# A change to a kernel

A Trainium2 kernel in Tile for eight cores. Each change is traced through the code before it is run; then its result is given, and at the end why.

## The inputs

From the reference program:

~~~python
kernel_name = 'mk_adaln_d1_jaxref_r8_597daf'
~~~

The reference program's inputs, by name, type and shape, before any split over the cores:

~~~text
L0_attn_x: bfloat16 [4, 512, 128]
L0_attn_emb_weight: bfloat16 [32, 16]
L0_attn_qkv_w: bfloat16 [3072, 128]
L0_attn_o_w: bfloat16 [128, 1024]
L0_ffn_router_w: bfloat16 [160, 128]
L0_ffn_expert_bias: bfloat16 [160]
L0_ffn_w_gate: bfloat16 [160, 64, 128]
L0_ffn_w_down: bfloat16 [160, 128, 64]
L0_ffn_w_gate_shared: bfloat16 [64, 128]
L0_ffn_w_down_shared: bfloat16 [128, 64]
L0_c: bfloat16 [4, 128]
L0_wmod: bfloat16 [128, 768]
~~~

## The kernel

This version passes the check below. Lines that stand in the diff are not repeated here, as marked.

~~~python
import numpy as np
import ml_dtypes
from concourse import mybir
import concourse.bass as bass
BF = mybir.dt.bfloat16
F32 = mybir.dt.float32
I32 = mybir.dt.int32
AF = mybir.ActivationFunctionType
OP = mybir.AluOpType
AX = mybir.AxisListType
OKSUM = 128 * 32 + 16 * 512
LOWS = [0, 1, 2, 3, 4, 5, 6, 7, 8, 12, 16, 23, 32, 46, 64, 91]
def input_shard_spec():
    return {
        "L0_attn_x": (("core_a", "core_b"), None, None),
        "L0_c": (("core_a", "core_b"), None),
    }
def _bucket(rel):
    a = abs(rel)
    b = max(k for k in range(16) if LOWS[k] <= a)
    return b + (16 if rel > 0 else 0)
def _bias_select():
    d = np.zeros((2, 32, 512), np.float32)
    for half, s in ((0, 1), (1, -1)):
        far = 31 if s > 0 else 15
        for n in range(511):
            d[half, _bucket(s * (255 - n)), n] += 1.0
            d[half, far, n] -= 1.0
    return d
def kernel(tc, ins, outs):
    nc = tc.nc
    bf16 = ml_dtypes.bfloat16
    eye = np.eye(128, dtype=np.float32)
    c_sel = nc.inline_tensor(_bias_select().astype(bf16), name="c_sel")
    c_perm = nc.inline_tensor(np.stack([np.concatenate([eye[::-1], eye], 1), np.concatenate([eye, eye[::-1]], 1)]).astype(bf16), name="c_perm")
    c_eye = nc.inline_tensor(eye.astype(bf16), name="c_eye")
    c_eye32 = nc.inline_tensor(eye, name="c_eye32")
    x = ins["L0_attn_x"]
    cv = ins["L0_c"]
    wmod = ins["L0_wmod"]
    qkv = ins["L0_attn_qkv_w"]
    o_w = ins["L0_attn_o_w"]
    emb = ins["L0_attn_emb_weight"]
    rw = ins["L0_ffn_router_w"]
    eb = ins["L0_ffn_expert_bias"]
    wg = ins["L0_ffn_w_gate"].rearrange("e i h -> (e i) h")
    wd = ins["L0_ffn_w_down"]
    wgs = ins["L0_ffn_w_gate_shared"]
# ... lines 49 to 61 stand in the diff
        pa = st_a.enter_context(tc.psum_pool(name="pa", bufs=4))
        wup = cst.tile([128, 512], BF, name="wup")
        nc.vector.memset(wup[:], 0.0)
        pe_half = nc.tensor.snap(nc.tensor.partition_id() % 2)
        xt = cst.tile([128, 4, 128], BF, name="xt")
# ... lines 67 to 73 stand in the diff
        nc.gpsimd.dma_start(out=em[:], in_=emb[:, :])
        p_half = nc.gpsimd.snap(nc.gpsimd.partition_id() % 2)
        perm = cst.tile([128, 256], BF, name="perm")
        nc.gpsimd.dma_start(out=perm[:], in_=c_perm[bass.ds(p_half, 1), :, :].rearrange("o p f -> p (o f)"))
        wm = cst.tile([128, 768], BF, name="wm")
        nc.sync.dma_start(out=wm[:], in_=wmod[:, :])
        wq = cst.tile([128, 3072], BF, name="wq")
        for j in range(3):
            nc.sync.dma_start_transpose(out=wq[:, 1024 * j:1024 * j + 1024].unsqueeze(1), in_=qkv[1024 * j:1024 * j + 1024, :])
        wgT = cst.tile([128, 10240], BF, name="wgT")
        wdD = cst.tile([128, 20480], BF, name="wdD")
        owT = cst.tile([128, 8, 128], BF, name="owT")
        rwT = cst.tile([128, 160], BF, name="rwT")
        wgsT = cst.tile([128, 64], BF, name="wgsT")
        xres = cst.tile([128, 2, 128], BF, name="xres")
        def fuse_wd(eng, k):
            o = 1 if k >= 8 else 0
            blk = wdD[64:128, 2048 * k:2048 * k + 2048].rearrange("p (k r) -> p k r", r=256)
            eng.tensor_copy(blk[:, :, o:o + 128], blk[:, :, o + 127:o + 255])
        def wd_ap(p):
            c = 256 * p + (1 if p >= 64 else 0)
            return wdD[:, c:c + 128]
        def warm(pool, tag, n):
            wps = pool.tile([128, 512], F32, name="wps", tag=tag)
            for _ in range(n):
# ... lines 99 to 109 stand in the diff
        nc.vector.memset(V[:, :, :, 64:65], 1.0)
        cex = cst.tile([128, 1], F32, name="cex")
        crec = cst.tile([128, 1], F32, name="crec")
# ... lines 113 to 122 stand in the diff
        rs1 = cst.tile([128, 4], F32, name="rs1")
        xn = cst.tile([128, 4, 128], BF, name="xn")
        hT = cst.tile([128, 512], BF, name="hT")
        hTq = cst.tile([128, 256], BF, name="hTq")
        warm(pa, "pa", 3)
        e_ps = pa.tile([16, 512], F32, name="e_ps", tag="pa")
        nc.tensor.matmul(e_ps[:], lhsT=em[:], rhs=sel[:, bass.ds(pe_half, 1), :].rearrange("p o f -> p (o f)"), start=True, stop=True)
        warm(pa, "pa", 3)
        e_sb = cst.tile([16, 512], BF, name="e_sb")
        nc.scalar.activation(cex[:], cT[:], AF.Exp, scale=-1.0)
        nc.scalar.activation(e_sb[:], e_ps[:], AF.Exp)
        nc.gpsimd.dma_start(out=e_dram[:, :], in_=e_sb[:])
        nc.vector.bn_stats(st1[:, 0, :], xt[:, 0, :])
        nc.vector.tensor_scalar(cex[:], cex[:], 1.0, None, OP.add)
        nc.vector.bn_stats(st1[:, 1, :], xt[:, 1, :])
        nc.vector.reciprocal(crec[:], cex[:])
        nc.vector.bn_stats(st1[:, 2, :], xt[:, 2, :])
# ... lines 140 to 150 stand in the diff
                nc.tensor.matmul(modc_ps[:, n:n + 1], lhsT=wm[:, 128 * j:128 * j + 128], rhs=schl[:, z:z + 1], start=(z == 0), stop=(z == 1))
        warm(pa, "pa", 1)
        nmr = cst.tile([128, 1], F32, name="nmr")
        nc.vector.tensor_scalar(nmr[:], mv1[:, 3, 0:1], rs1[:, 3:4], -1.0, OP.mult, OP.mult)
        for a in range(3):
            nc.vector.tensor_scalar(xn[:, a, :], xt[:, a, :], mv1[:, a, 0:1], rs1[:, a:a + 1], OP.subtract, OP.mult)
        nc.scalar.activation(xn[:, 3, :], xt[:, 3, :], AF.Identity, scale=rs1[:, 3:4], bias=nmr[:])
        nc.vector.tensor_add(modc[:], modc_ps[:], madd[:])
        hq_ps = pa.tile([128, 256], F32, name="hq_ps", tag="pa")
        h_ps = [pa.tile([128, 256], F32, name=f"h_ps{z}", tag="pa") for z in range(2)]
        for a in range(4):
            xa = xn[:, bass.ds(pe_half * (3 - 2 * a) + a, 1), :].rearrange("p o d -> p (o d)")
            if a < 2:
                nc.tensor.matmul(hq_ps[:, 128 * a:128 * a + 128], lhsT=xa, rhs=perm[:, 128:256], start=True, stop=True)
            nc.tensor.matmul(h_ps[a // 2][:, 128 * (a % 2):128 * (a % 2) + 128], lhsT=xa, rhs=perm[:, 0:128], start=True, stop=True)
        warm(big, "big", 2)
# ... lines 167 to 177 stand in the diff
        nc.sync.dma_start(out=idn32[:], in_=c_eye32[:, :])
        ebias = cst.tile([1, 160], BF, name="ebias")
# ... lines 180 to 280 stand in the diff
        selx = cst.tile([32, 32, 64], BF, name="selx")
# ... lines 282 to 559 stand in the diff
                            nc.vector.tensor_add(sf[:, 128 * a:128 * a + 128], sf[:, 128 * a:128 * a + 128], B[:, o:o + 128])
                        mxr = wrk.tile([128, 1], F32, name="mxr")
# ... lines 562 to 568 stand in the diff
                        for a in range(4):
                            nc.tensor.transpose(tp_ps[:, 128 * a:128 * a + 128], pf[:, 128 * a:128 * a + 128], idn[:])
                        nc.vector.tensor_copy(pf[:, 512:1024], tp_ps[:])
# ... lines 572 to 587 stand in the diff
~~~

## The check

Each version is built for the chip and then run in the instruction-level simulator with its race detector on. The run must end, and the outputs must be finite and agree with the reference within bounds. A version can fail by a data race, a semaphore race, a deadlock, NaN or inf, wrong values, a read of memory that it has not written, or a refusal by the build. The simulator fills memory that was never written with NaN and refuses most reads of bytes that still belong to an earlier tile. Tile gives a tile its slot at its first write; tiles of one tag take their slots in the order in which the code first writes them, while other ready work may be reordered; a deadlock over slots is found when the kernel is built. The race detector takes semaphore waits and drains, with what follows from them, as order. Queue order serves between TensorE's matmuls and transposes, except in the row-tile case below; on another engine it does not order a compute instruction's write after an earlier compute instruction's read, whatever the distance. It also counts as data races, when nothing orders them, two engines on one PSUM bank and 32-partition quadrant, reads included; two matmuls from different row tiles of one tiling mode into one bank and quadrant; and two Pool instructions in which different Q7 cores both read or both write the same 16 partitions, the cores being counted from each operand's start partition. A wait on an engine's compute instruction covers its earlier compute instructions. Most reads of SBUF or PSUM bytes last written under another tensor's name are refused, padding included.

## Change 1, to the kernel above

~~~diff
--- before.py
+++ after.py
@@ -49,13 +49,15 @@
     wds = ins["L0_ffn_w_down_shared"]
     b_dram = nc.dram_tensor("b_scr", [16, 512], F32)
     e_dram = nc.dram_tensor("e_scr", [16, 512], BF)
-    c_dram = nc.dram_tensor("c_scr", [128, 256], BF)
+    c_dram = [nc.dram_tensor(f"c_scr{t}", [128, 128], BF) for t in range(2)]
     from contextlib import ExitStack
     ET = mybir.EngineType
     with ExitStack() as st:
         cst = st.enter_context(tc.sbuf_pool(name="cst", bufs=1))
-        wrk = st.enter_context(tc.sbuf_pool(name="wrk", bufs=2))
-        rng = st.enter_context(tc.sbuf_pool(name="rng", bufs=14))
+        wrk = st.enter_context(tc.sbuf_pool(name="wrk", bufs=3))
+        prg = st.enter_context(tc.sbuf_pool(name="prg", bufs=5))
+        srg = st.enter_context(tc.sbuf_pool(name="srg", bufs=20))
+        crg = st.enter_context(tc.sbuf_pool(name="crg", bufs=3))
         big = st.enter_context(tc.psum_pool(name="big", bufs=2))
         st.enter_context(tc.manual_schedule(engines={ET.PE, ET.Activation, ET.DVE, ET.Pool, ET.SP}))
         st_a = ExitStack()
@@ -67,7 +69,7 @@
         nc.sync.dma_start(out=xt[:], in_=x[0].rearrange("(a p) d -> p a d", p=128))
         cT = cst.tile([128, 1], BF, name="cT")
         nc.scalar.dma_start(out=cT[:], in_=cv.rearrange("o d -> d o"))
-        nc.scalar.preload_act_table_set("natural_log_exp_and_others")
+        nc.scalar.preload_act_table_set("exp_and_others")
         sel = cst.tile([32, 2, 512], BF, name="sel")
         nc.gpsimd.dma_start(out=sel[:], in_=c_sel.rearrange("o p f -> p o f"))
         em = cst.tile([32, 16], BF, name="em")
@@ -99,11 +101,11 @@
                 nc.tensor.matmul(wps[:], lhsT=wup[:, 0:128], rhs=wup[:], start=True, stop=True)
         one_k = cst.tile([1, 128], BF, name="one_k")
         one_c = cst.tile([128, 1], F32, name="one_c")
-        eps = cst.tile([128, 1], F32, name="eps")
         madd = cst.tile([128, 4], F32, name="madd")
         V = cst.tile([128, 4, 16, 65], BF, name="V")
-        nc.vector.memset(eps[:], 1e-5)
         nc.vector.memset(one_k[:], 1.0)
+        nhalf = cst.tile([128, 4], F32, name="nhalf")
+        nc.vector.memset(nhalf[:], -0.5)
         nc.vector.memset(one_c[:], 1.0)
         nc.vector.memset(madd[:], 0.0)
         nc.vector.memset(madd[:, 1::2], 1.0)
@@ -113,10 +115,8 @@
         sc32 = cst.tile([128, 1], F32, name="sc32")
         schl = cst.tile([128, 2], BF, name="schl")
         schl_b = cst.tile([128, 2, 128], BF, name="schl_b")
-        modg = cst.tile([128, 2, 128], F32, name="modg")
         gsgn = cst.tile([128, 2, 128], F32, name="gsgn")
         gate = cst.tile([128, 2, 128], F32, name="gate")
-        gmag = cst.tile([128, 2, 128], F32, name="gmag")
         modc = cst.tile([128, 4], F32, name="modc")
         st1 = cst.tile([128, 4, 6], F32, name="st1")
         mv1 = cst.tile([128, 4, 2], F32, name="mv1")
@@ -140,11 +140,11 @@
         nc.vector.tensor_mul(sc32[:], cT[:], crec[:])
         nc.vector.bn_stats(st1[:, 3, :], xt[:, 3, :])
         nc.vector.tensor_copy(schl[:, 0:1], sc32[:])
+        nc.vector.tensor_sub(schl[:, 1:2], sc32[:], schl[:, 0:1])
         for a in range(4):
             nc.vector.bn_aggr(mv1[:, a, :], st1[:, a, :])
-        nc.vector.tensor_sub(schl[:, 1:2], sc32[:], schl[:, 0:1])
-        nc.scalar.activation(rs1[:], mv1[:, :, 1], AF.Ln, bias=eps[:])
-        nc.scalar.activation(rs1[:], rs1[:], AF.Exp, scale=-0.5)
+        nc.gpsimd.tensor_scalar(rs1[:], mv1[:, :, 1], 1e-5, None, OP.add)
+        nc.gpsimd.tensor_tensor(rs1[:], rs1[:], nhalf[:], OP.pow)
         modc_ps = pa.tile([128, 4], F32, name="modc_ps", tag="pa")
         for n, j in enumerate((0, 1, 3, 4)):
             for z in range(2):
@@ -167,11 +167,6 @@
         nc.scalar.activation(hTq[:], hq_ps[:], AF.Identity, scale=modc[:, 1:2], bias=modc[:, 0:1])
         for z in range(2):
             nc.vector.tensor_scalar(hT[:, 256 * z:256 * z + 256], h_ps[z][:], modc[:, 1:2], modc[:, 0:1], OP.mult, OP.add)
-        E = cst.tile([128, 16, 384], BF, name="E")
-        base = e_dram[:, :]
-        for g in range(4):
-            src = bass.AP(base.tensor, 4 * g * 512, [[1, 128], [512, 4], [1, 384]])
-            nc.sync.dma_start(out=E[:, 4 * g:4 * g + 4, :], in_=src)
         idn = cst.tile([128, 128], BF, name="idn")
         nc.sync.dma_start(out=idn[:], in_=c_eye[:, :])
         idn32 = cst.tile([128, 128], F32, name="idn32")
@@ -180,101 +175,97 @@
         nc.sync.dma_start(out=ebias[:], in_=eb[:].unsqueeze(0))
         wds_n = cst.tile([128, 64], BF, name="wds_n")
         nc.sync.dma_start(out=wds_n[:], in_=wds[:, :])
-        s_half = nc.sync.snap(nc.sync.partition_id() % 2)
-        nc.sync.dma_start(out=xres[:], in_=x[0, bass.ds(s_half * 256, 256), :].rearrange("(p t) d -> p t d", t=2))
         nc.sync.dma_start_transpose(out=owT[:], in_=o_w[:, :])
         nc.sync.dma_start_transpose(out=rwT[:].unsqueeze(1), in_=rw[:, :])
         nc.sync.dma_start_transpose(out=wgsT[:].unsqueeze(1), in_=wgs[:, :])
+        s_half = nc.sync.snap(nc.sync.partition_id() % 2)
+        E = cst.tile([128, 16, 384], BF, name="E")
+        base = e_dram[:, :]
+        for g in range(4):
+            src = bass.AP(base.tensor, 4 * g * 512, [[1, 128], [512, 4], [1, 384]])
+            nc.sync.dma_start(out=E[:, 4 * g:4 * g + 4, :], in_=src)
         for q in range(4):
             nc.sync.dma_start_transpose(out=wgT[:, 2560 * q:2560 * q + 2560].unsqueeze(1), in_=wg[2560 * q:2560 * q + 2560, :])
+        for t in range(2):
+            nc.sync.dma_start(out=xres[:, t, :], in_=x[0, bass.ds(s_half * (384 - 256 * t) + 128 * t, 128), :])
         wd_flat = wd[:, :, :]
-        WCH = [0, 32, 64, 96, 128, 160]
-        for q in range(5):
-            r0 = 128 * WCH[q] - (q == 4)
-            nr = 128 * (WCH[q + 1] - WCH[q])
+        def load_wd(q):
+            r0 = 4096 * q - (q == 4)
             nc.sync.dma_start_transpose(
-                out=wdD[:, 128 * WCH[q]:128 * WCH[q + 1]].unsqueeze(1),
-                in_=bass.AP(wd_flat.tensor, 64 * r0, [[64, nr], [1, 128]]))
+                out=wdD[:, 4096 * q:4096 * q + 4096].unsqueeze(1),
+                in_=bass.AP(wd_flat.tensor, 64 * r0, [[64, 4096], [1, 128]]))
+        load_wd(0)
+        load_wd(1)
         QT = cst.tile([128, 8, 256], BF, name="QT")
         KT = cst.tile([128, 8, 512], BF, name="KT")
-        aT = cst.tile([128, 8, 256], BF, name="aT")
+        aT = cst.tile([128, 8, 2, 128], BF, name="aT")
         rec = cst.tile([128, 8, 2, 2, 1], F32, name="rec")
-        Pt, Av, As, Tp = {}, {}, {}, {}
+        Pt, Av, As, Tp, Sp = {}, {}, {}, {}, {}
+        ORD = [(1, 0, 2, 3), (2, 1, 0, 3)]
         def evac(eng, out, in_):
             if eng is nc.scalar:
                 nc.scalar.activation(out, in_, AF.Copy)
             else:
                 eng.tensor_copy(out, in_)
-        Qp = {}
         def proj_q(p, eng=nc.vector):
             q_ps = pa.tile([128, 256], F32, name="q_ps", tag="pa")
             nc.tensor.matmul(q_ps[:], lhsT=wq[:, 128 * p:128 * p + 128], rhs=hTq[:], start=True, stop=True)
-            Qp[p] = q_ps
-            if eng is not None:
-                evac(eng, QT[:, p, :], q_ps[:])
+            evac(eng, QT[:, p, :], q_ps[:])
         def proj_k(p):
-            if p == 0:
-                for z in range(2):
-                    k_ps = pa.tile([128, 256], F32, name="k_ps", tag="pa")
-                    nc.tensor.matmul(k_ps[:], lhsT=wq[:, 1024:1152], rhs=hT[:, 256 * z:256 * z + 256], start=True, stop=True)
-                    nc.vector.tensor_copy(KT[:, 0, 256 * z:256 * z + 256], k_ps[:])
-                    if z == 0:
-                        scores(0, 0)
-                return
             k_ps = pa.tile([128, 512], F32, name="k_ps", tag="pa")
             nc.tensor.matmul(k_ps[:], lhsT=wq[:, 1024 + 128 * p:1024 + 128 * p + 128], rhs=hT[:], start=True, stop=True)
             nc.vector.tensor_copy(KT[:, p, :], k_ps[:])
-        def proj_v(a, g, pool, tag, eng):
-            v_ps = pool.tile([128, 8, 64], F32, name="v_ps", tag=tag)
+        def proj_v(a, g, eng):
+            v_ps = pa.tile([128, 8, 64], F32, name="v_ps", tag="pa")
             nc.tensor.matmul(v_ps[:], lhsT=hT[:, 128 * a:128 * a + 128], rhs=wq[:, 2048 + 512 * g:2048 + 512 * g + 512], start=True, stop=True)
-            if eng is nc.scalar:
-                nc.scalar.activation(V[:, a, 8 * g:8 * g + 8, 0:64], v_ps[:], AF.Copy)
-            else:
-                eng.tensor_copy(V[:, a, 8 * g:8 * g + 8, 0:64], v_ps[:])
-        def scores(p, c):
-            if c == 0:
-                Pt[p] = rng.tile([128, 2, 4, 256], BF, name="P", tag="r4")
-            s_ps = big.tile([128, 2, 2, 256], F32, name="s_ps", tag="big")
-            for a in range(2):
-                ka = 2 * c + a
+            evac(eng, V[:, a, 8 * g:8 * g + 8, 0:64], v_ps[:])
+        def scores(i, slots=range(4)):
+            t, p = divmod(i, 8)
+            if i not in Sp:
+                Sp[i] = big.tile([128, 2, 4, 128], F32, name="s_ps", tag="big")
+                Pt[i] = prg.tile([128, 2, 4, 128], BF, name="P", tag="p2")
+            for s_ in slots:
+                ka = ORD[t][s_]
                 for h in range(2):
                     nc.tensor.matmul(
-                        s_ps[:, h, a, :],
+                        Sp[i][:, h, s_, :],
                         lhsT=KT[64 * h:64 * h + 64, p, 128 * ka:128 * ka + 128],
-                        rhs=QT[64 * h:64 * h + 64, p, :], start=True, stop=True)
-            nc.scalar.activation(Pt[p][:, :, 2 * c:2 * c + 2, :], s_ps[:], AF.Exp, scale=0.125)
-        def emul0(p):
-            P = Pt[p]
-            Eb = E[:, 2 * p:2 * p + 2, :]
-            nc.gpsimd.tensor_mul(P[:, :, 1, :], P[:, :, 1, :], Eb[:, :, 0:256])
-            nc.vector.tensor_mul(P[:, :, 0, :], P[:, :, 0, :], Eb[:, :, 128:384])
-        def emul2(p):
-            P = Pt[p]
-            nc.vector.tensor_mul(P[:, :, 2, 128:256], P[:, :, 2, 128:256], E[:, 2 * p:2 * p + 2, 0:128])
-        def av_mm(p):
-            P = Pt[p]
-            av = pa.tile([128, 2, 2, 65], F32, name="av", tag="pa")
-            Av[p] = av
-            for qt in range(2):
-                for h in range(2):
-                    for n, a in enumerate((3, 0, 2, 1)):
-                        nc.tensor.matmul(av[:, qt, h, :], lhsT=P[:, h, a, 128 * qt:128 * qt + 128], rhs=V[:, a, 2 * p + h, :], start=(n == 0), stop=(n == 3))
-        def norm(p):
-            av = Av[p]
-            nc.vector.reciprocal(rec[:, p], av[:, :, :, 64:65])
-            As[p] = wrk.tile([128, 2, 2, 64], BF, name="a_sb")
-            nc.vector.tensor_mul(As[p][:], av[:, :, :, 0:64], rec[:, p].to_broadcast([128, 2, 2, 64]))
-        def transp_mm(p, a_sb, pool=None):
+                        rhs=QT[64 * h:64 * h + 64, p, 128 * t:128 * t + 128], start=True, stop=True)
+        def expo(i, a=0, b=4):
+            nc.scalar.activation(Pt[i][:, :, a:b, :], Sp[i][:, :, a:b, :], AF.Exp, scale=0.125)
+        def emul(i):
+            t, p = divmod(i, 8)
+            P = Pt[i]
+            Eb = E[:, 2 * p:2 * p + 2, :].rearrange("p h (s q) -> p h s q", q=128)
+            if t == 0:
+                nc.gpsimd.tensor_mul(P[:, :, 0:2, :], P[:, :, 0:2, :], Eb[:, :, 0:2, :])
+            else:
+                nc.gpsimd.tensor_mul(P[:, :, 0, :], P[:, :, 0, :], Eb[:, :, 0, :])
+                nc.vector.tensor_mul(P[:, :, 1:3, :], P[:, :, 1:3, :], Eb[:, :, 1:3, :])
+        def av_mm(i):
+            t, p = divmod(i, 8)
+            P = Pt[i]
+            av = pa.tile([128, 2, 65], F32, name="av", tag="pa")
+            Av[i] = av
+            for h in range(2):
+                for n, s_ in enumerate((3, 2, 1, 0)):
+                    nc.tensor.matmul(av[:, h, :], lhsT=P[:, h, s_, :], rhs=V[:, ORD[t][s_], 2 * p + h, :], start=(n == 0), stop=(n == 3))
+        def norm(i):
+            t, p = divmod(i, 8)
+            av = Av[i]
+            nc.vector.reciprocal(rec[:, p, t], av[:, :, 64:65])
+            As[i] = wrk.tile([128, 2, 64], BF, name="a_sb")
+            nc.vector.tensor_mul(As[i][:], av[:, :, 0:64], rec[:, p, t].to_broadcast([128, 2, 64]))
+        def transp_mm(i, a_sb, pool=None):
             if pool is None:
-                t_ps = pa.tile([128, 256], F32, name="t_ps", tag="pa")
+                t_ps = pa.tile([128, 128], F32, name="t_ps", tag="pa")
             else:
-                t_ps = pool.tile([128, 256], F32, name="t_ps", tag="ps")
-            for i in range(2):
-                src = a_sb[:, bass.ds(pe_half * (1 - 2 * i) + i, 1), :, :].rearrange("p o h d -> p (o h d)")
-                nc.tensor.matmul(t_ps[:, 128 * i:128 * i + 128], lhsT=src, rhs=perm[:, 128:256], start=True, stop=True)
-            Tp[p] = t_ps
-        def transp_evac(p, eng):
-            evac(eng, aT[:, p, :], Tp[p][:])
+                t_ps = pool.tile([128, 128], F32, name="t_ps", tag="ps")
+            nc.tensor.matmul(t_ps[:], lhsT=a_sb[:].rearrange("p h d -> p (h d)"), rhs=perm[:, 128:256], start=True, stop=True)
+            Tp[i] = t_ps
+        def transp_evac(i, eng):
+            t, p = divmod(i, 8)
+            evac(eng, aT[:, p, t, :], Tp[i][:])
         rga = cst.tile([128, 128], F32, name="rga")
         xdg = cst.tile([128, 2, 128], F32, name="xdg")
         rw32 = cst.tile([128, 160], F32, name="rw32")
@@ -282,278 +273,291 @@
         wdsT = cst.tile([64, 128], BF, name="wdsT")
         cntE = cst.tile([16, 1], F32, name="cntE")
         ejk = cst.tile([16, 512], BF, name="ejk")
+        lok = cst.tile([128, 32], F32, name="lok")
+        cnt = cst.tile([128, 1], F32, name="cnt")
+        okf = cst.tile([1, 1], I32, name="okf")
+        att, xps, lgp, cbp, acc, Su, Ct = {}, {}, {}, {}, {}, {}, {}
+        def gates():
+            modg_ps = pa.tile([128, 2, 128], F32, name="modg_ps", tag="pa")
+            for n, j in enumerate((2, 5)):
+                for z in range(2):
+                    nc.tensor.matmul(modg_ps[:, n, :], lhsT=schl_b[:, z, :], rhs=wm[:, 128 * j:128 * j + 128], start=(z == 0), stop=(z == 1))
+            nc.vector.tensor_scalar(gsgn[:], modg_ps[:], 0.0, -0.5, OP.is_ge, OP.add)
+            nc.vector.tensor_copy(gate[:], modg_ps[:])
+            nc.vector.scalar_tensor_tensor(gate[:], gate[:], -1.0, gate[:], OP.mult, OP.max)
+            nc.vector.scalar_tensor_tensor(gate[:], gate[:], 0.5, gsgn[:], OP.max, OP.mult)
         def aside(i):
-            if i == 0:
-                nc.gpsimd.tensor_copy(schl_b[:], schl[:].unsqueeze(2).to_broadcast([128, 2, 128]))
-                modg_ps = pa.tile([128, 2, 128], F32, name="modg_ps", tag="pa")
-                for n, j in enumerate((2, 5)):
-                    for z in range(2):
-                        nc.tensor.matmul(modg_ps[:, n, :], lhsT=schl_b[:, z, :], rhs=wm[:, 128 * j:128 * j + 128], start=(z == 0), stop=(z == 1))
-                nc.scalar.activation(modg[:], modg_ps[:], AF.Copy)
             if i == 1:
-                nc.gpsimd.tensor_scalar(gsgn[:], modg[:], 0.0, 2.0, OP.is_ge, OP.mult)
-            if i == 2:
-                nc.gpsimd.tensor_scalar(gsgn[:], gsgn[:], -1.0, None, OP.add)
-            if i == 3:
-                nc.gpsimd.tensor_mul(gmag[:], modg[:], gsgn[:])
-            if i == 4:
-                nc.gpsimd.tensor_scalar(gmag[:], gmag[:], 0.25, None, OP.max)
-            if i == 5:
-                nc.scalar.activation(rga[:], gmag[:, 0, :], AF.Ln)
-                nc.scalar.activation(rga[:], rga[:], AF.Exp, scale=-1.0)
-                nc.gpsimd.tensor_mul(gate[:], gmag[:], gsgn[:])
+                gates()
+            if i == 9:
                 nc.gpsimd.tensor_copy(rw32[:], rwT[:])
-            if i == 6:
-                nc.gpsimd.tensor_mul(rga[:], rga[:], gsgn[:, 0, :])
-                nc.gpsimd.tensor_mul(xdg[:], xres[:], rga[:].unsqueeze(1).to_broadcast([128, 2, 128]))
                 ds_ps = pa.tile([64, 128], BF, name="ds_ps", tag="pa")
                 nc.tensor.transpose(ds_ps[:], wds_n[:], idn[:])
                 nc.vector.tensor_copy(wdsT[:], ds_ps[:])
-                nc.vector.tensor_scalar(ejk[:], e_sb[:], 1e-10, None, OP.is_ge)
-                nc.vector.scalar_tensor_tensor(ejk[:], e_sb[:], 1e10, ejk[:], OP.is_le, OP.mult, accum_out=cntE[:])
-        lok = cst.tile([128, 32], F32, name="lok")
-        cnt = cst.tile([128, 1], F32, name="cnt")
-        okf = cst.tile([1, 1], I32, name="okf")
-        okp = []
-        def range_check(i):
-            recf = rec[:].rearrange("p a b c o -> p (a b c o)")
-            if i == 0:
-                nc.vector.tensor_scalar(lok[:], recf, 1e-30, None, OP.is_ge)
-                nc.vector.scalar_tensor_tensor(lok[:], recf, 1e20, lok[:], OP.is_le, OP.mult, accum_out=cnt[:])
-            else:
-                ok_ps = pa.tile([1, 1], F32, name="ok_ps", tag="pa")
-                nc.tensor.matmul(ok_ps[:], lhsT=cnt[:], rhs=one_c[:], start=True, stop=False)
-                nc.tensor.matmul(ok_ps[:], lhsT=cntE[:], rhs=one_c[0:16, :], start=False, stop=True)
-                nc.vector.tensor_copy(okf[:], ok_ps[:])
-        att = {}
-        def oproj(t, ps):
-            if t not in att:
-                att[t] = big.tile([128, 128], F32, name=f"att{t}", tag="big")
-                nc.tensor.matmul(att[t][:], lhsT=idn32[:], rhs=xdg[:, t, :], start=True, stop=False)
-            for p in ps:
-                nc.tensor.matmul(att[t][:], lhsT=aT[:, p, t::2], rhs=owT[:, p, :], start=False, stop=(p == 7))
-        late_q = set()
-        proj_q(0, nc.scalar)
-        proj_k(0)
-        proj_v(0, 0, pa, "pa", nc.scalar)
-        scores(0, 1)
-        proj_q(1)
-        proj_k(1)
-        proj_v(1, 0, pa, "pa", nc.scalar)
-        for p in range(8):
-            if p == 7:
-                emul0(7)
-            if p >= 1:
-                emul2(p - 1)
-                if 2 <= p + 1 < 8 and p + 1 in late_q:
-                    evac(nc.vector, QT[:, p + 1, :], Qp[p + 1][:])
-                av_mm(p - 1)
-                norm(p - 1)
-            if p < 7:
-                emul0(p)
-                scores(p + 1, 0)
-            if 1 <= p < 7:
-                transp_mm(p - 1, As[p - 1])
-                transp_evac(p - 1, nc.vector if p < 6 else nc.scalar)
-            if p < 6:
-                proj_k(p + 2)
-            if p < 7:
-                scores(p + 1, 1)
-            if p == 0:
-                proj_v(2, 0, pa, "pa", nc.vector)
-                proj_v(3, 0, pa, "pa", nc.scalar)
-            if 1 <= p < 5:
-                proj_v(p - 1, 1, pa, "pa", nc.scalar)
-            if p < 6:
-                late_q.add(p + 2)
-                proj_q(p + 2, None)
-            if p < 7:
-                aside(p)
-        emul2(7)
-        oproj(0, range(6))
-        transp_mm(6, As[6])
-        transp_evac(6, nc.scalar)
-        av_mm(7)
-        norm(7)
-        range_check(0)
-        oproj(0, [6])
-        oproj(1, range(7))
-        transp_mm(7, As[7])
-        range_check(1)
-        transp_evac(7, nc.scalar)
-        oproj(0, [7])
-        oproj(1, [7])
-        for k in range(10):
-            fuse_wd(nc.gpsimd, k)
-        for k in range(2):
-            nc.gpsimd.tensor_copy(selx[:, 16 * k:16 * k + 16, :], idn[0:32, 16 * k:16 * k + 16].unsqueeze(2).to_broadcast([32, 16, 64]))
-        st_a.close()
-        avp = st.enter_context(tc.psum_pool(name="avp", bufs=2))
-        psp = st.enter_context(tc.psum_pool(name="psp", bufs=2))
+            if i == 7:
+                nc.vector.reciprocal(rga[:], gate[:, 0, :])
+                nc.gpsimd.tensor_mul(xdg[:], xres[:], rga[:].unsqueeze(1).to_broadcast([128, 2, 128]))
+            if i in (10, 11):
+                k = i - 10
+                nc.gpsimd.tensor_copy(selx[:, 16 * k:16 * k + 16, :], idn[0:32, 16 * k:16 * k + 16].unsqueeze(2).to_broadcast([32, 16, 64]))
         x1 = cst.tile([128, 2, 128], F32, name="x1")
         st2 = cst.tile([128, 2, 6], F32, name="st2")
         mv2 = cst.tile([128, 2, 2], F32, name="mv2")
         rs2 = cst.tile([128, 2], F32, name="rs2")
         xn2 = cst.tile([128, 2, 128], F32, name="xn2")
-        xc2 = cst.tile([128, 2, 128], F32, name="xc2")
-        hhi = cst.tile([128, 256], BF, name="hhi")
-        hfu = cst.tile([128, 256], F32, name="hfu")
-        pex = cst.tile([128, 2, 160], F32, name="pex")
+        hhi = cst.tile([128, 2, 128], BF, name="hhi")
+        hfu = cst.tile([128, 2, 128], F32, name="hfu")
         prb = cst.tile([128, 2, 160], F32, name="prb")
         prz = cst.tile([128, 2, 160], F32, name="prz")
+        msk = cst.tile([128, 2, 160], F32, name="msk")
         mx8 = cst.tile([128, 2, 8], F32, name="mx8")
         sm = cst.tile([128, 2], F32, name="sm")
         rsm = cst.tile([128, 2], F32, name="rsm")
         cmb = cst.tile([128, 2, 160], BF, name="cmb")
-        cbT = cst.tile([128, 256], BF, name="cbT")
-        cb0 = cst.tile([32, 256], BF, name="cb0")
-        ssh = cst.tile([64, 256], BF, name="ssh")
+        cbT = cst.tile([128, 2, 128], BF, name="cbT")
+        cb0 = cst.tile([32, 2, 128], BF, name="cb0")
+        ssh = cst.tile([64, 2, 128], BF, name="ssh")
         xsh = cst.tile([128, 2, 128], F32, name="xsh")
         yt = cst.tile([128, 2, 128], F32, name="yt")
         NS = 16
-        def tail(first, yout):
-            if first:
-                warm(avp, "av", 8)
+        mode = ["pa"]
+        def ptile(shape, dt, name):
+            if mode[0] == "pa":
+                return pa.tile(shape, dt, name=name, tag="pa")
+            return psp.tile(shape, dt, name=name, tag="ps")
+        def oproj(t, ps):
+            if t not in att:
+                att[t] = ptile([128, 128], F32, f"att{t}")
+                nc.tensor.matmul(att[t][:], lhsT=idn32[:], rhs=xdg[:, t, :], start=True, stop=False)
+            for p in ps:
+                nc.tensor.matmul(att[t][:], lhsT=aT[:, p, t, :], rhs=owT[:, p, :], start=False, stop=(p == 7))
+        def x1_stage(t):
+            nc.vector.tensor_mul(x1[:, t, :], att[t][:], gate[:, 0, :])
+            nc.vector.bn_stats(st2[:, t, :], x1[:, t, :])
+            nc.vector.bn_aggr(mv2[:, t, :], st2[:, t, :])
+            nc.gpsimd.tensor_scalar(rs2[:, t:t + 1], mv2[:, t, 1:2], 1e-5, None, OP.add)
+            nc.gpsimd.tensor_tensor(rs2[:, t:t + 1], rs2[:, t:t + 1], nhalf[:, 0:1], OP.pow)
+            nc.vector.tensor_scalar(xn2[:, t, :], x1[:, t, :], mv2[:, t, 0:1], rs2[:, t:t + 1], OP.subtract, OP.mult)
+        def x2_mm(t):
+            xps[t] = ptile([128, 128], F32, f"x2_ps{t}")
+            nc.tensor.transpose(xps[t][:], xn2[:, t, :], idn32[:])
+        def x2_evac(t):
+            nc.vector.tensor_scalar(hfu[:, t, :], xps[t][:], modc[:, 3:4], modc[:, 2:3], OP.mult, OP.add)
+            nc.vector.tensor_copy(hhi[:, t, :], hfu[:, t, :])
+        def lg_mm(t):
+            lgp[t] = ptile([128, 160], F32, f"lg_ps{t}")
+            nc.tensor.matmul(lgp[t][:], lhsT=one_k[:], rhs=ebias[:], start=True, stop=False)
+            nc.tensor.matmul(lgp[t][:], lhsT=hfu[:, t, :], rhs=rw32[:], start=False, stop=True)
+        def lg_post(t):
+            nc.vector.max(mx8[:, t, :], lgp[t][:])
+            nc.vector.match_replace(prz[:, t, :], mx8[:, t, :], lgp[t][:], -3.0e38)
+            nc.gpsimd.tensor_scalar(msk[:, t, :], prz[:, t, :], -2.9e38, None, OP.is_le)
+            nc.scalar.activation(prb[:, t, :], lgp[t][:], AF.Tanh, scale=0.5)
+        def cmb_stage(t):
+            nc.vector.scalar_tensor_tensor(cmb[:, t, :], prb[:, t, :], 1.0, msk[:, t, :], OP.add, OP.mult, accum_out=sm[:, t:t + 1])
+            cbp[t] = ptile([128, 2, 128], BF, f"cb_ps{t}")
+            nc.tensor.transpose(cbp[t][:, 0, :], cmb[:, t, 2 * NS:160], idn[:])
+            nc.tensor.transpose(cbp[t][0:32, 1, :], cmb[:, t, 0:2 * NS], idn[:])
+        def cb_evac(t):
+            nc.vector.tensor_copy(cbT[:, t, :], cbp[t][:, 0, :])
+            nc.gpsimd.dma_start(out=bass.AP(c_dram[t][:, :].tensor, 0, [[128, 64], [8192, 2], [1, 128]]), in_=cbT[:, t, :])
+            nc.vector.tensor_copy(cb0[:, t, :], cbp[t][0:32, 1, :])
+        def fetch(t, c):
+            C = crg.tile([128, 16, 128], BF, name="C", tag="c4")
+            Ct[t, c] = C
+            for par in range(2):
+                src = bass.AP(c_dram[t][:, :].tensor, par * 8192 + (c - 1) * 2048, [[0, 64], [128, 16], [1, 128]])
+                nc.sync.dma_start(out=C[64 * par:64 * par + 64, :, :], in_=src)
+        def up(t, g):
+            S = srg.tile([128, 8, 128], BF, name="S", tag="s2")
+            Su[t, g] = S
+            u_ps = big.tile([128, 8, 128], F32, name="u_ps", tag="big")
+            for j in range(8):
+                p = 8 * g + j
+                nc.tensor.matmul(u_ps[:, j, :], lhsT=wgT[:, 128 * p:128 * p + 128], rhs=hhi[:, t, :], start=True, stop=True)
+            nc.scalar.activation(S[:], u_ps[:], AF.Silu)
+        def weigh(t, g):
+            S = Su[t, g]
+            if 8 * g < NS:
+                for z in range(2):
+                    cs_ps = psp.tile([128, 4, 128], F32, name="cs_ps", tag="ps")
+                    for j in range(4):
+                        p = 8 * g + 4 * z + j
+                        nc.tensor.matmul(cs_ps[:, j, :], lhsT=selx[:, 2 * p:2 * p + 2, :], rhs=cb0[:, t, :], start=True, stop=True)
+                    nc.vector.tensor_mul(S[:, 4 * z:4 * z + 4, :], S[:, 4 * z:4 * z + 4, :], cs_ps[:])
             else:
-                att.clear()
-                for t in range(2):
-                    oproj(t, range(8))
-            for t in range(2):
-                nc.vector.tensor_mul(x1[:, t, :], att[t][:], gate[:, 0, :])
-            for t in range(2):
-                nc.vector.bn_stats(st2[:, t, :], x1[:, t, :])
-            for t in range(2):
-                nc.vector.bn_aggr(mv2[:, t, :], st2[:, t, :])
-            nc.scalar.activation(rs2[:], mv2[:, :, 1], AF.Ln, bias=eps[:])
-            nc.scalar.activation(rs2[:], rs2[:], AF.Exp, scale=-0.5)
-            for t in range(2):
-                nc.vector.tensor_scalar(xc2[:, t, :], x1[:, t, :], mv2[:, t, 0:1], None, OP.subtract)
-            nc.vector.tensor_scalar(xn2[:, 0, :], xc2[:, 0, :], rs2[:, 0:1], None, OP.mult)
-            nc.scalar.activation(xn2[:, 1, :], xc2[:, 1, :], AF.Copy, scale=rs2[:, 1:2])
-            x2_ps = [psp.tile([128, 128], F32, name=f"x2_ps{t}", tag="ps") for t in range(2)]
-            for t in range(2):
-                nc.tensor.transpose(x2_ps[t][:], xn2[:, t, :], idn32[:])
-            lg_ps = [avp.tile([128, 160], F32, name=f"lg_ps{t}", tag="av") for t in range(2)]
-            for t in range(2):
-                nc.tensor.matmul(lg_ps[t][:], lhsT=one_k[:], rhs=ebias[:], start=True, stop=False)
-            def sl(t):
-                return slice(128 * t, 128 * t + 128)
-            nc.vector.tensor_scalar(hfu[:, sl(0)], x2_ps[0][:], modc[:, 3:4], modc[:, 2:3], OP.mult, OP.add)
-            nc.scalar.activation(hfu[:, sl(1)], x2_ps[1][:], AF.Identity, scale=modc[:, 3:4], bias=modc[:, 2:3])
-            nc.vector.tensor_copy(hhi[:], hfu[:])
-            for t in range(2):
-                nc.tensor.matmul(lg_ps[t][:], lhsT=hfu[:, sl(t)], rhs=rw32[:], start=False, stop=True)
-            nc.vector.max(mx8[:, 0, :], lg_ps[0][:])
-            nc.vector.match_replace(prz[:, 0, :], mx8[:, 0, :], lg_ps[0][:], -3.0e38)
-            for t in (1, 0):
-                nc.scalar.activation(pex[:, t, :], lg_ps[t][:], AF.Tanh, scale=0.5)
-            nc.vector.max(mx8[:, 1, :], lg_ps[1][:])
-            nc.vector.match_replace(prz[:, 1, :], mx8[:, 1, :], lg_ps[1][:], -3.0e38)
-            nc.scalar.activation(prb[:], pex[:], AF.Identity, bias=one_c[:])
-            St, Ct, Up = [], {}, {}
-            cbase = c_dram[:, :]
-            def up(n):
-                if n % 2 == 0:
-                    St.append(rng.tile([128, 8, 256], BF, name="S", tag="r4"))
-                u_ps = big.tile([128, 4, 256], F32, name="u_ps", tag="big")
-                for j in range(4):
-                    p = 4 * n + j
-                    nc.tensor.matmul(u_ps[:, j, :], lhsT=wgT[:, 128 * p:128 * p + 128], rhs=hhi[:], start=True, stop=True)
-                nc.scalar.activation(St[n // 2][:, 4 * (n % 2):4 * (n % 2) + 4, :], u_ps[:], AF.Silu)
-            up(0)
-            up(1)
-            sh_ps = psp.tile([64, 256], F32, name="sh_ps", tag="ps")
+                o = 8 * (g % 2)
+                nc.vector.tensor_mul(S[:], S[:], Ct[t, g // 2][:, o:o + 8, :])
+        def down(t, g):
+            if g == 0:
+                acc[t] = avp.tile([128, 128], F32, name=f"acc{t}", tag="av")
+            for j in range(8):
+                p = 8 * g + j
+                nc.tensor.matmul(acc[t][:], lhsT=Su[t, g][:, j, :], rhs=wd_ap(p), start=(p == 0), stop=(p == 79))
+        sps = {}
+        def shared_up():
+            sh_ps = psp.tile([64, 2, 128], F32, name="sh_ps", tag="ps")
             nc.tensor.matmul(sh_ps[:], lhsT=wgsT[:], rhs=hhi[:], start=True, stop=True)
             nc.scalar.activation(ssh[:], sh_ps[:], AF.Silu)
-            cb_ps = psp.tile([128, 2, 256], BF, name="cb_ps", tag="ps")
+        def shared_down():
+            sps[0] = psp.tile([128, 2, 128], F32, name="os_ps", tag="ps")
             for t in range(2):
-                nc.vector.scalar_tensor_tensor(cmb[:, t, :], prz[:, t, :], -2.9e38, prb[:, t, :], OP.is_le, OP.mult, accum_out=sm[:, t:t + 1])
-                nc.tensor.transpose(cb_ps[:, 0, sl(t)], cmb[:, t, 32:160], idn[:])
-                nc.tensor.transpose(cb_ps[0:32, 1, sl(t)], cmb[:, t, 0:32], idn[:])
-            up(2)
-            up(3)
-            nc.vector.tensor_copy(cbT[:], cb_ps[:, 0, :])
-            nc.sync.dma_start(out=c_dram[:, :], in_=cbT[:])
-            nc.vector.tensor_copy(cb0[:], cb_ps[0:32, 1, :])
-            acc = [None, None]
-            Cs = {}
-            def select(n):
-                for z in range(2):
-                    p = 4 * n + 2 * z
-                    cs_ps = psp.tile([128, 2, 256], F32, name="cs_ps", tag="ps")
-                    for j in range(2):
-                        nc.tensor.matmul(cs_ps[:, j, :], lhsT=selx[:, 2 * (p + j):2 * (p + j) + 2, :], rhs=cb0[:], start=True, stop=True)
-                    o = 4 * (n % 2) + 2 * z
-                    S = St[n // 2]
-                    nc.vector.tensor_mul(S[:, o:o + 2, :], S[:, o:o + 2, :], cs_ps[:])
-            def mult(n):
-                S = St[n // 2]
-                o = 4 * (n % 2)
-                nc.vector.tensor_mul(S[:, o:o + 4, :], S[:, o:o + 4, :], Ct[n // 2][:, o:o + 4, :])
-            def down(n):
-                if n == 0:
-                    for t in range(2):
-                        acc[t] = avp.tile([128, 128], F32, name=f"acc{t}", tag="av")
-                S = St[n // 2]
-                o = 4 * (n % 2)
-                for j in range(4):
-                    p = 4 * n + j
-                    for t in range(2):
-                        nc.tensor.matmul(acc[t][:], lhsT=S[:, o + j, sl(t)], rhs=wd_ap(p), start=(p == 0), stop=(p == 79))
-            def fetch(g):
-                C = rng.tile([128, 8, 256], BF, name="C", tag="r4")
-                Ct[g] = C
-                for par in range(2):
-                    src = bass.AP(cbase.tensor, (16 * g + par - 2 * NS) * 256, [[0, 64], [512, 8], [1, 256]])
-                    nc.sync.dma_start(out=C[64 * par:64 * par + 64, :, :], in_=src)
-            for g in range(NS // 8, 10):
-                fetch(g)
-            order = "s0 s1 Y u4 d0 s2 u5 d1 s3 u6 d2 u7 d3 u8 u9 u10 Z".split()
-            for n in range(11, 20):
-                order += [f"d{n - 7}", f"u{n}"]
-            order += [f"d{n}" for n in range(13, 20)]
-            for o in order:
-                if o == "Y":
-                    os_ps = psp.tile([128, 2, 128], F32, name="os_ps", tag="ps")
-                    for t in range(2):
-                        nc.tensor.matmul(os_ps[:, t, :], lhsT=ssh[:, sl(t)], rhs=wdsT[:], start=True, stop=True)
-                elif o == "Z":
-                    nc.vector.tensor_mul(xsh[:], os_ps[:], gate[:, 1:2, :].to_broadcast([128, 2, 128]))
-                    nc.gpsimd.tensor_add(xsh[:], xsh[:], x1[:])
-                    nc.vector.tensor_scalar(rsm[:], sm[:], 2e-9, 0.4, OP.add, OP.mult)
-                    nc.vector.reciprocal(rsm[:], rsm[:])
-                elif o[0] == "u":
-                    up(int(o[1:]))
-                elif o[0] == "s":
-                    select(int(o[1:]))
-                else:
-                    n = int(o[1:])
-                    if 4 * n >= NS:
-                        mult(n)
-                    down(n)
-            for t in range(2):
-                nc.vector.scalar_tensor_tensor(yt[:, t, :], acc[t][:], rsm[:, t:t + 1], gate[:, 1, :], OP.mult, OP.mult)
-            nc.vector.tensor_add(yout[:], yt[:], xsh[:])
+                nc.tensor.matmul(sps[0][:, t, :], lhsT=ssh[:, t, :], rhs=wdsT[:], start=True, stop=True)
+        def shared_add():
+            nc.vector.tensor_mul(xsh[:], sps[0][:], gate[:, 1:2, :].to_broadcast([128, 2, 128]))
+            nc.gpsimd.tensor_add(xsh[:], xsh[:], x1[:])
+            nc.vector.tensor_scalar(rsm[:], sm[:], 2e-9, 0.4, OP.add, OP.mult)
+            nc.vector.reciprocal(rsm[:], rsm[:])
+        def finish(t, yout):
+            nc.vector.scalar_tensor_tensor(yt[:, t, :], acc[t][:], rsm[:, t:t + 1], gate[:, 1, :], OP.mult, OP.mult)
+            nc.vector.tensor_add(yout[:, t, :], yt[:, t, :], xsh[:, t, :])
+        def range_check(k):
+            if k == 0:
+                nc.vector.tensor_scalar(ejk[:], e_sb[:], 1e-10, None, OP.is_ge)
+                nc.vector.scalar_tensor_tensor(ejk[:], e_sb[:], 1e10, ejk[:], OP.is_le, OP.mult, accum_out=cntE[:])
+                recf = rec[:].rearrange("p a b c o -> p (a b c o)")
+                nc.vector.tensor_scalar(lok[:], recf, 1e-30, None, OP.is_ge)
+                nc.vector.scalar_tensor_tensor(lok[:], recf, 1e20, lok[:], OP.is_le, OP.mult, accum_out=cnt[:])
+            else:
+                ok_ps = psp.tile([1, 1], F32, name="ok_ps", tag="ps")
+                nc.tensor.matmul(ok_ps[:], lhsT=cnt[:], rhs=one_c[:], start=True, stop=False)
+                nc.tensor.matmul(ok_ps[:], lhsT=cntE[:], rhs=one_c[0:16, :], start=False, stop=True)
+                nc.vector.tensor_copy(okf[:], ok_ps[:])
+        proj_q(0, nc.scalar)
+        proj_k(0)
+        scores(0, (0, 1))
+        scores(0, (2, 3))
+        expo(0, 0, 2)
+        expo(0, 2, 4)
+        proj_q(1)
+        proj_k(1)
+        proj_v(0, 0, nc.scalar)
+        proj_v(1, 0, nc.scalar)
+        nc.gpsimd.tensor_scalar(schl_b[:], schl[:].unsqueeze(2).to_broadcast([128, 2, 128]), 2.0, None, OP.mult)
+        emul(0)
+        for i in range(16):
+            if i > 0:
+                expo(i)
+            if i + 1 < 16:
+                scores(i + 1)
+            if i >= 3:
+                transp_evac(i - 3, nc.vector)
+            if i < 6:
+                proj_k(i + 2)
+                proj_q(i + 2)
+            if i == 0:
+                proj_v(2, 0, nc.vector)
+                proj_v(3, 0, nc.scalar)
+            if 1 <= i < 5:
+                proj_v(i - 1, 1, nc.scalar)
+            if i == 9:
+                oproj(0, range(6))
+            if i >= 1:
+                av_mm(i - 1)
+                norm(i - 1)
+            if i >= 2:
+                transp_mm(i - 2, As[i - 2])
+            if i > 0:
+                emul(i)
+            aside(i)
+            if i == 10:
+                oproj(0, [6, 7])
+                x1_stage(0)
+            if i == 11:
+                x2_mm(0)
+                x2_evac(0)
+            if i == 12:
+                lg_mm(0)
+                lg_post(0)
+            if i == 13:
+                cmb_stage(0)
+            if i == 14:
+                cb_evac(0)
+        A, B = 0, 1
+        nc.scalar.preload_act_table_set("silu_and_others")
+        transp_evac(13, nc.vector)
+        transp_mm(14, As[14])
+        up(A, 0)
+        av_mm(15)
+        norm(15)
+        transp_evac(14, nc.vector)
+        up(A, 1)
+        oproj(1, range(7))
+        transp_mm(15, As[15])
+        transp_evac(15, nc.vector)
+        oproj(1, [7])
+        x1_stage(1)
+        st_a.close()
+        avp = st.enter_context(tc.psum_pool(name="avp", bufs=2))
+        psp = st.enter_context(tc.psum_pool(name="psp", bufs=2))
+        mode[0] = "psp"
         y = cst.tile([128, 2, 128], BF, name="y")
         y2 = cst.tile([128, 2, 128], BF, name="y2")
-        tail(True, y)
+        for k in range(4):
+            fuse_wd(nc.gpsimd, k)
+        fetch(A, 1)
+        load_wd(2)
+        fetch(A, 2)
+        x2_mm(1)
+        x2_evac(1)
+        up(A, 2)
+        lg_mm(1)
+        weigh(A, 0)
+        lg_post(1)
+        up(A, 3)
+        down(A, 0)
+        cmb_stage(1)
+        weigh(A, 1)
+        cb_evac(1)
+        for k in range(4, 6):
+            fuse_wd(nc.gpsimd, k)
+        up(A, 4)
+        down(A, 1)
+        fetch(B, 1)
+        load_wd(3)
+        fetch(A, 3)
+        fetch(B, 2)
+        load_wd(4)
+        fetch(A, 4)
+        fetch(B, 3)
+        fetch(B, 4)
+        ups = [(A, 5), (B, 0), (B, 1), (B, 2), (B, 3), (A, 6), (A, 7), (B, 4), (B, 5), (A, 8), (A, 9), (B, 6), (B, 7), (B, 8), (B, 9)]
+        downs = [(A, 2), (A, 3), (B, 0), (B, 1), (A, 4), (A, 5), (B, 2), (B, 3), (A, 6), (A, 7), (B, 4), (B, 5), (A, 8), (A, 9), (B, 6), (B, 7), (B, 8), (B, 9)]
+        for n in range(18):
+            if n < 15:
+                up(*ups[n])
+            if n == 1:
+                shared_up()
+            if n == 4:
+                shared_down()
+                range_check(0)
+            if n == 6:
+                shared_add()
+                range_check(1)
+                for k in range(6, 10):
+                    fuse_wd(nc.gpsimd, k)
+            weigh(*downs[n])
+            down(*downs[n])
+            if downs[n] == (A, 9):
+                finish(A, y)
+        finish(B, y)
         okv = nc.values_load(okf[0:1, 0:1], min_val=0, max_val=16384)
         with tc.If(okv < OKSUM):
             eb_ps = psp.tile([16, 512], F32, name="eb_ps", tag="ps")
             nc.tensor.matmul(eb_ps[:], lhsT=em[:], rhs=sel[:, bass.ds(pe_half, 1), :].rearrange("p o f -> p (o f)"), start=True, stop=True)
-            eb_sb = rng.tile([16, 1024], F32, name="eb_sb", tag="r4")
+            eb_sb = prg.tile([16, 512], F32, name="eb_sb", tag="p2")
             nc.vector.tensor_copy(eb_sb[:, 0:512], eb_ps[:])
             nc.sync.dma_start(out=b_dram[:, :], in_=eb_sb[:, 0:512])
             bbase = b_dram[:, :]
             for p in range(8):
-                a_sb = wrk.tile([128, 2, 2, 64], BF, name="a_sb")
+                a_sb = [wrk.tile([128, 2, 64], BF, name="a_sb") for _ in range(2)]
                 for h in range(2):
-                    B = rng.tile([128, 1024], F32, name="B", tag="r4")
+                    B = prg.tile([128, 512], F32, name="B", tag="p2")
                     nc.sync.dma_start(out=B[:, 0:384], in_=bass.AP(bbase.tensor, (2 * p + h) * 512, [[1, 128], [1, 384]]))
                     for qt in range(2):
                         f_ps = psp.tile([128, 512], F32, name="f_ps", tag="ps")
                         nc.tensor.matmul(f_ps[:], lhsT=QT[64 * h:64 * h + 64, p, 128 * qt:128 * qt + 128], rhs=KT[64 * h:64 * h + 64, p, :], start=True, stop=True)
-                        sf = rng.tile([128, 1024], F32, name="sf", tag="r4")
+                        sf = prg.tile([128, 512], F32, name="sf", tag="p2")
                         nc.vector.tensor_scalar(sf[:, 0:512], f_ps[:], 0.125, None, OP.mult)
                         for a in range(2 + qt):
                             o = 128 * (1 - a + qt)
@@ -562,7 +566,7 @@
                         nc.vector.reduce_max(mxr[:], sf[:, 0:512], axis=AX.X)
                         nc.vector.tensor_scalar(mxr[:], mxr[:], -1.0, None, OP.mult)
                         lsum = wrk.tile([128, 1], F32, name="lsum")
-                        pf = rng.tile([128, 2048], BF, name="pf", tag="r4")
+                        pf = prg.tile([128, 1024], BF, name="pf", tag="p2")
                         nc.scalar.activation(pf[:, 0:512], sf[:, 0:512], AF.Exp, bias=mxr[:], accum_out=lsum[:])
                         nc.vector.reciprocal(lsum[:], lsum[:])
                         tp_ps = psp.tile([128, 512], BF, name="tp_ps", tag="ps")
@@ -572,16 +576,38 @@
                         fo_ps = avp.tile([128, 64], F32, name="fo_ps", tag="av")
                         for a in range(4):
                             nc.tensor.matmul(fo_ps[:], lhsT=pf[:, 512 + 128 * a:640 + 128 * a], rhs=V[:, a, 2 * p + h, 0:64], start=(a == 0), stop=(a == 3))
-                        nc.vector.tensor_scalar(a_sb[:, qt, h, :], fo_ps[:], lsum[:], None, OP.mult)
-                transp_mm(p, a_sb, psp)
-                transp_evac(p, nc.vector)
-            tail(False, y2)
+                        nc.vector.tensor_scalar(a_sb[qt][:, h, :], fo_ps[:], lsum[:], None, OP.mult)
+                for qt in range(2):
+                    transp_mm(8 * qt + p, a_sb[qt], psp)
+                    transp_evac(8 * qt + p, nc.vector)
+            att.clear()
+            for t in range(2):
+                oproj(t, range(8))
+                x1_stage(t)
+                x2_mm(t)
+                x2_evac(t)
+                lg_mm(t)
+                lg_post(t)
+                cmb_stage(t)
+                cb_evac(t)
+            shared_up()
+            shared_down()
+            shared_add()
+            for t in range(2):
+                for g in range(10):
+                    if g % 2 == 0 and 8 * g >= NS:
+                        fetch(t, g // 2)
+                    up(t, g)
+                    weigh(t, g)
+                    down(t, g)
+                finish(t, y2)
             nc.gpsimd.tensor_copy(y[:], y2[:])
         every = cst.tile([128, 8, 256], BF, name="every")
         with tc.collective(replica_groups=[list(range(8))], shared_outs=[every[:]], sems=1) as cc:
             (recv,) = cc.sems
             cc.remote_dma_broadcast_einops(every[:], y[:].rearrange("p t d -> p (t d)"), remote_sem=recv, repeat="R p f -> S p R f")
             cc.wait_inc(recv, 16, acquire=[every[:]])
-        out = outs[0].rearrange("b s d -> (b s) d").rearrange("(r p t) d -> p r (t d)", r=8, p=128, t=2)
-        nc.sync.dma_start(out=out[:, 0:4], in_=every[:, 0:4, :])
-        nc.scalar.dma_start(out=out[:, 4:8], in_=every[:, 4:8, :])
+        for t in range(2):
+            for k, eng in enumerate((nc.sync, nc.scalar)):
+                dst = bass.AP(outs[0][:, :, :].tensor, 128 * (128 * t + k * (384 - 256 * t)), [[128, 128], [512 * 128, 4], [1, 128]])
+                eng.dma_start(out=dst, in_=every[:, k::2, 128 * t:128 * t + 128])
~~~

### Trace

1. Hunks in order.
 - `c_dram` becomes two [128,128] DRAM tensors. `rng` (14 slots) becomes `prg` 5, `srg` 20 and `crg` 3; `wrk` goes from 2 to 3.
 - The preload set changes. `eps`, `modg` and `gmag` go; `nhalf` comes.
 - `rs1` moves from ScalarE to Pool, using `OP.pow`.
 - The loads of `E` and `xres` move, `xres` gets another row layout, and the five pieces of the wd load are now issued by `load_wd`.
 - Attention becomes 16 steps (t,p) with `Sp`, `Pt`, `ORD` and a reshaped `aT`.
 - The gate arithmetic changes. The tail is split per token tile t, with new fetch, up and down orders.
 - The fallback and the output DMAs follow the new layout.

2. Row layout. `xres[:, t, :]` reads from `s_half * (384 - 256 * t) + 128 * t`: half 0 gives rows 0 and 128, half 1 gives 384 and 256. For half 1, `hq_ps` uses block 3 and then 2 with reversed `perm[:,128:256]`, so query q of t=0 is row 511-q. `transp_mm` multiplies by the same reversal, so column n is row 384+n, which agrees. The output offset `128 * (128 * t + k * (384 - 256 * t))` gives rows 0,128 for k=0 and 384,256 for k=1. `every[:, k::2, ...]` picks the four cores of that half. This closes.

3. Does `ORD` pair the right bias block? For half 0, key kk of tile a is row 128a+127-kk, so n = 255-rel = kk + 128(1-(a-t)) + q. Block s is therefore 1-(a-t). For t=0, a=1 uses s=0 and a=0 uses s=1; `(1,0,2,3)` with `Eb[:, :, 0:2, :]` matches. For t=1, a=2,1,0 use s=0,1,2, and `(2,1,0,3)` matches. Tile 3 is at least 129 rows away from t=1, beyond the last threshold 91, so its factor is 1. Half 1 gives the same n. Closed.

4. Gates. `schl_b` carries a factor of 2, so `modg_ps` is 2m. `gsgn` is ±0.5, and max(2|m|, 0.5) times ±0.5 is sign·max(|m|, 0.25), the old value. `schl_b` is written on Pool before the loop; `gates()` runs at i=1; `rga` and `xdg` come at i=7, before `oproj(0, range(6))` at i=9. Closed.

5. PSUM. `s_ps` is 2·4·128·4 = 4096 bytes, with h choosing the 2 KiB bank. Row tiles at 0 and 64 thus write different banks. The Trainium skill's page on PSUM says different row tiles may not enter one bank together; `Sp[i][:, h, s_, :]` avoids that. `big` takes 4 banks and `pa` 4; later `avp` and `psp` take 2+2. `cs_ps` is 4·128·4 = 2048 bytes, one bank.

6. Slots of `pa`. At i=9 `transp_evac(6)` frees a slot; then `att0`, `av` 8, `t_ps` 7 and `ds_ps` are at most four even before norm frees `av`. At i=10 `transp_evac(7)` precedes `oproj(0, [6, 7])`, and `x1_stage(0)` frees `att0`. From i=13 to 14 `cb_ps0`, one `t_ps` and one `av` are live. In the end part `att1`, one `t_ps` and `av` fit. In `psp`, `lg_ps1` stays open over `weigh(A, 0)`, whose two `cs_ps` reuse the other slot; `cb_ps1` over `weigh(A, 1)` is alike.

7. Slots of `crg`: 3 slots, fetches in order A1,A2,B1,A3,B2,A4,B3,B4. Can SP block for ever at A3, written before the weighs that free A1? A1 is freed by `weigh(A, 3)` at n=1, which needs ups, `wgT` and A1, all earlier on SP. B2 waits for A2, freed at n=5. `load_wd(4)` stands behind B2 and first feeds fuses 8 and 9 at n=6. A4 waits for B1 (n=7), B3 for A3 (n=9), B4 for B2 (n=11); their uses come at n=12, 14 and 16. Consumption is in the fetch order and no cycle appears, since other engines' ready work may go ahead of a blocked fetch. `srg` has 20 slots for 20 tiles, so the main path never waits.

8. The wd path. `load_wd(0)` and `load_wd(1)` cover columns 0..8191, fuses 0..3. `load_wd(2)` precedes fuses 4,5; loads 3 and 4 precede fuses 6..9 at n=6. `down(A, 4)` is n=4 and `down(A, 6)` is n=8, each after its fuse.

9. Router scatter. `cbT[:, t, :]`, 128 rows, goes to `[[128, 64], [8192, 2], [1, 128]]`. Row 2i+par lands at 128i+8192par, and `fetch` reads `par * 8192 + (c - 1) * 2048`, pair 16(c-1) onwards. With `NS` = 16, chunk c holds pairs 16c..16c+15, as `Ct[t, g // 2]` expects. The sides have shapes [64,2,128] and [128,128] with equal element counts. May a DMA take that? The skill's DMA page picks the engine count as a divisor of both sides' slowest dims and measures sides with dims split differently, so unequal splits are legal on the chip; a builder shape check remains a small risk.

10. Pool. `rs1` and `rs2` use an add and then a `tensor_tensor` pow on SBUF fp32, same cores throughout. Values are (var+1e-5)^-0.5, as before. The skill does not say whether Pool has pow; a small refusal risk. Fuses start at partition 64, so their cores differ from those of full-height operations such as `msk`. Is that a race? The passing kernel runs full-height `emul0(7)` ahead of fuse 0 on Pool with no printed wait between them, so either different bytes are not counted or the wait is generated; the new neighbours touch different tensors too. This closes by inference only.

11. Space. Constants sum to about 145.8 kB: `wdD` 40960, `wgT` 20480, `E` 12288, `V` 8320, `KT` 8192, `wq` 6144 and some fifty smaller tiles. Ring pools are 10240+40960+12288 = 63488 bytes. That gives about 209312; `wrk` adds about 960 and the tiny tiles, padded to 32 bytes, about 1000: near 211300 against about 208 KiB. It fits narrowly. Growth over the passing kernel is about 3 kB (rings +6144, `msk` +1280, less `modg`, `gmag`, `xc2`, `pex`).

12. Remaining reads. `V` group 0 is complete at i=0, before `av_mm(0)`; group 1 is complete at i=4, before `av_mm(4)` at i=5. `rec` is complete after `norm(15)`, before `range_check(0)`; its 32·128 plus 16·512 equals `OKSUM`. `prz` and `msk` are written per t before `cmb_stage`. (tanh+1)·mask equals the old product. In the fallback `sf`, `B` and `pf` shrink to 2048 bytes, and their largest indices (512, 384, 1024) fit; the name `B` is rebound only after its last use as 1.

13. Weighing: no step found a fault. The riskiest access is the `crg` ring, with SP blocking on slots freed later; it closes on `weigh(A, 3)` at n=1 needing nothing behind the blocked fetch. Narrow SBUF space, the unequal DMA shapes and Pool pow leave residual risk of a refusal. The forecast is a pass.

Verdict before the run: it passes the check (chance of passing: 73 in 100).

### Result

The version passed the check.

## Why change 1 passed

A near version read memory that it had not written, or went out of bounds:

~~~text
concourse.bass_interp.WorkerFailure: Worker process crashed during simulation: 1 (exit code 1), 2 (exit code 1), 3 (exit code 1), 4 (exit code 1), 5 (exit code 1), 6 (exit code 1), 7 (exit code 1), 8 (exit code 1)
Worker 1 raised RuntimeError: Attempt to read data for sbuf tensor wdD_141 (id: 15) accessed memory that's uninitialized
(The other workers' errors are in this exception's `raised`, and on stderr.)
~~~

From that version to this one:

~~~diff
--- before.py
+++ after.py
@@ -494,5 +494,5 @@
         y = cst.tile([128, 2, 128], BF, name="y")
         y2 = cst.tile([128, 2, 128], BF, name="y2")
-        for k in range(10):
+        for k in range(4):
             fuse_wd(nc.gpsimd, k)
         fetch(A, 1)
@@ -510,4 +510,6 @@
         weigh(A, 1)
         cb_evac(1)
+        for k in range(4, 6):
+            fuse_wd(nc.gpsimd, k)
         up(A, 4)
         down(A, 1)
@@ -533,4 +535,6 @@
                 shared_add()
                 range_check(1)
+                for k in range(6, 10):
+                    fuse_wd(nc.gpsimd, k)
             weigh(*downs[n])
             down(*downs[n])
~~~

The easiest place to break was the split weight load. `load_wd(q)` fills columns 4096q to 4096q+4095 of `wdD`, and `fuse_wd` for block k reads and rewrites within columns 2048k to 2048k+2047 in partitions 64 to 127. Each load therefore feeds two fuses. Loads 0 and 1 stand before the attention loop and cover blocks 0 to 3. Loads 2, 3 and 4 come later, among the fetches.

This version keeps every fuse after its load in the code. `for k in range(4):` stands before `load_wd(2)`, `for k in range(4, 6):` after it, and `for k in range(6, 10):`, at n=6, after `load_wd(4)`. Blocks 4 and 6 are first used by `down(A, 4)` at n=4 and `down(A, 6)` at n=8, both later still.

The near version ran `for k in range(10):` before `load_wd(2)`. Its message names uninitialized `wdD`. The access is a fuse of blocks 4 to 9, block 4 first in the code, whose columns from 8192 no earlier line had written; the message names only the tensor, but the diff moves nothing except these fuses.

The rule comes from the code and the message: a read is ordered behind a write traced before it, and one traced ahead of its only writer finds unwritten memory.

The trace in hindsight. No step's conclusion proves false here, but the measurement that step 9 cites for sides split differently was not made on trn2, so it did not show such splits legal on this chip. Step 8 decided it: it matched loads to fuses, with `load_wd(2)` before blocks 4 and 5 and loads 3 and 4 before blocks 6 to 9. The recount agrees, and each down comes after its fuse. It did not spell out that fusing early would be an unwritten read.

Step 7's ring also recounts: A1 is freed at n=1, A2 at n=5, B1 at n=7, A3 at n=9 and B2 at n=11. The result settles the doubts left open for the build and simulator: Pool `pow`, the unequal DMA shapes and the space total. Step 10 rested on a guess about how the detector treats fuses beside full-height Pool work; step 11's sum can be recounted, since every tile is printed above or in the diff, and comes to about the same.

To carry over. When a large load is split into pieces issued later, map each piece's column range to every in-place pass and matmul that uses it, and check that each consumer is written after the piece it needs.
